# A change to a kernel

A Trainium2 kernel in Tile. Each change is traced through the code before it is run; then its result is given, and at the end why.

## The inputs

From the reference program:

~~~python
kernel_name = 'mk_sandwich_d1_jaxref_r4_62c996'
~~~

The reference program's inputs, by name, type and shape:

~~~text
L0_attn_video: float32 [8, 512, 256]
L0_attn_Wq: float32 [256, 256]
L0_attn_bq: float32 [256]
L0_attn_Wk: float32 [256, 256]
L0_attn_bk: float32 [256]
L0_attn_Wv: float32 [256, 256]
L0_attn_bv: float32 [256]
L0_attn_Wo: float32 [256, 256]
L0_attn_bo: float32 [256]
L0_attn_proj: float32 [64, 16]
L0_attn_W1: float32 [1024, 256]
L0_attn_b1: float32 [1024]
L0_attn_W2: float32 [256, 1024]
L0_attn_b2: float32 [256]
L0_attn_g2: float32 [256]
L0_attn_be2: float32 [256]
L0_attn_g3: float32 [256]
L0_attn_be3: float32 [256]
L0_ffn_gate_w: float32 [8, 256]
L0_ffn_ln_w: float32 [256]
L0_ffn_ln_b: float32 [256]
L0_ffn_fc1s: float32 [8, 1024, 256]
L0_ffn_b1s: float32 [8, 1024]
L0_ffn_fc2s: float32 [8, 256, 1024]
L0_ffn_b2s: float32 [8, 256]
~~~

## The kernel

This version passes the check below. Parts that the changes do not touch are left out, as marked.

~~~python
from contextlib import ExitStack
import concourse.bass as bass
import concourse.tile as tile
from concourse import bass_isa, mybir
from concourse.bass import ts
from concourse.masks import make_identity
from concourse._compat import with_exitstack
F32 = mybir.dt.float32
BF = mybir.dt.bfloat16
I32 = mybir.dt.int32
AF = mybir.ActivationFunctionType
ALU = mybir.AluOpType
AX = mybir.AxisListType
PSUM = bass.MemoryType.PSUM
# ... lines 15 to 18 left out
def performer_moe_kernel(
# ... lines 20 to 30 left out
    cols: bass.AP,
# ... lines 32 to 36 left out
):
    nc = tc.nc
    P = 128
    T, D = x_in.shape
    NB, NT = 8, 4
    NC = T // P
    TB = NT * P
    KD = D // P
    H, DH, M = 16, 16, 64
    HC = H // KD
    FF = w1.shape[1]
    NF = FF // P
    E = gw.shape[1]
    CAP = T // E
    NJ = CAP // P
    XG = D + E + 1
    NORM = DH ** -0.25
    RATIO = M ** -0.5
    EPS_K = 1e-4
    LN_EPS = 1e-5
    const = ctx.enter_context(tc.tile_pool(name="const", bufs=1))
# ... lines 58 to 72 stand in the diff
    nc.gpsimd.iota(mod_i, pattern=[[-1, P]], base=P, channel_multiplier=1)
    nc.vector.tensor_scalar(mod_i, mod_i, E - 1, None, ALU.bitwise_and)
    same = sp.tile([P, P], BF, name="same")
    nc.vector.tensor_scalar(same, mod_i, 0.0, None, ALU.is_equal)
    before = sp.tile([P, P], BF, name="before")
    nc.gpsimd.affine_select(
        out=before, in_=same, compare_op=ALU.is_gt, fill=0.0,
        base=0, pattern=[[1, P]], channel_multiplier=-1,
    )
    ones_w = sp.tile([P, 2 * P], BF, name="ones_w")
    nc.gpsimd.memset(ones_w, 1.0)
    one_c = sp.tile([P, 1], F32, name="one_c")
    nc.gpsimd.memset(one_c, 1.0)
    pcol = sp.tile([P, 1], F32, name="pcol")
    nc.gpsimd.iota(
        pcol, pattern=[[0, 1]], base=0, channel_multiplier=1,
        allow_small_or_imprecise_dtypes=True,
    )
    ccol = sp.tile([P, NC, NJ], BF, name="ccol")
    nc.gpsimd.iota(
# ... lines 93 to 98 stand in the diff
        allow_small_or_imprecise_dtypes=True,
    )
    def row(i):
        return rows_sb[:, i, :]
    def row_n(i, n):
        return rows_sb[:, i : i + 1, :].to_broadcast([P, n, D])
    def ln_stats(src, n, tag):
        st = small.tile([P, n, 6], F32, tag="st", name=f"st_{tag}")
# ... lines 107 to 113 stand in the diff
        return mv, rs
    def plain(dst, src, mv, rs, i):
        nc.vector.tensor_scalar(
            dst, src, mv[:, i, 0:1], rs[:, i : i + 1], ALU.subtract, ALU.mult
        )
    def affine(dst, src, mv, rs, i, gi, bi):
        nc.vector.scalar_tensor_tensor(
            dst, src, mv[:, i, 0:1], row(gi), ALU.subtract, ALU.mult
# ... lines 122 to 127 stand in the diff
        for i in range(n):
            plain(dst[:, i, :], src[:, i, :], mv, rs, i)
        return mv, rs
    def ln_affine(dst, src, n, gi, bi, tag):
        mv, rs = ln_stats(src, n, tag)
        for i in range(n):
            affine(dst[:, i, :], src[:, i, :], mv, rs, i, gi, bi)
    def transposed(pool, dst, src, tag):
        for c in range(KD):
            pt = pool.tile([P, TB], F32, tag="mm", name=f"pt_{tag}_{c}")
            for t in range(NT):
                nc.tensor.transpose(pt[:, ts(t, P)], src[:, t, ts(c, P)], ident)
            nc.scalar.copy(dst[:, c, :], pt)
    with ExitStack() as attn:
        ps_px = attn.enter_context(tc.tile_pool(name="ps_px", bufs=2, space=PSUM))
        ps_mm = attn.enter_context(tc.tile_pool(name="ps_mm", bufs=3, space=PSUM))
        ps_sm = attn.enter_context(tc.tile_pool(name="ps_sm", bufs=1, space=PSUM))
        wp = attn.enter_context(tc.tile_pool(name="w", bufs=1))
        a2 = attn.enter_context(tc.tile_pool(name="a2", bufs=2))
        a1 = attn.enter_context(tc.tile_pool(name="a1", bufs=1))
        x0s = {}
        def load_x(b):
            x0 = a2.tile([P, NT, D], F32, tag="x0", name=f"x0_{b}", bufs=4)
            nc.sync.dma_start(
                x0, x_in[b * TB : (b + 1) * TB, :].rearrange("(t p) d -> p t d", p=P)
            )
            x0s[b] = x0
        wq_sb = wp.tile([P, KD, D], F32, name="wq_sb")
        wk_sb = wp.tile([P, KD, D], F32, name="wk_sb")
        wv_sb = wp.tile([P, KD, D], F32, name="wv_sb")
        wo_sb = wp.tile([P, KD, D], F32, name="wo_sb")
        w1_sb = wp.tile([P, KD, FF], F32, name="w1_sb")
        w2_sb = wp.tile([P, NF, D], F32, name="w2_sb")
        gw_sb = wp.tile([P, KD, E], F32, name="gw_sb")
        pj = wp.tile([P, HC, M], F32, name="pj")
        nc.gpsimd.memset(pj, 0.0)
        nc.sync.dma_start(wk_sb, wk.rearrange("(c p) o -> p c o", p=P))
        nc.sync.dma_start(wq_sb, wq.rearrange("(c p) o -> p c o", p=P))
        nc.scalar.dma_start(cols_sb, cols)
        for h in range(HC):
            nc.scalar.dma_start(pj[h * DH : (h + 1) * DH, h, :], projT)
        nc.vector.tensor_scalar(pj, pj, NORM, None, ALU.mult)
        nc.sync.dma_start(wv_sb, wv.rearrange("(c p) o -> p c o", p=P))
# ... lines 171 to 178 left out
        hsel = wp.tile([P, HC], F32, name="hsel")
        nc.gpsimd.memset(hsel, 0.5 * NORM * NORM)
        nc.gpsimd.affine_select(
            out=hsel, in_=hsel, compare_op=ALU.is_ge, fill=0.0,
            base=0, pattern=[[-DH, HC]], channel_multiplier=1,
        )
        nc.gpsimd.affine_select(
            out=hsel, in_=hsel, compare_op=ALU.is_ge, fill=0.0,
            base=DH - 1, pattern=[[DH, HC]], channel_multiplier=-1,
        )
        v_augs, ctxs = [], []
        for i in range(2):
            va = wp.tile([P, NT, H, DH + 1], F32, name=f"v_aug{i}")
            nc.gpsimd.memset(va, 1.0)
            v_augs.append(va)
            cb = wp.tile([P, H // 2, 2, DH + 1], F32, name=f"ctxb{i}")
            nc.gpsimd.memset(cb, 0.0)
            ctxs.append(cb)
        def project(b, xnT, w_sb, col, tag):
            qT = a1.tile([P, KD, TB], F32, tag=f"{tag}T", name=f"{tag}T_{b}")
            sq = a1.tile([P, KD, TB], F32, tag="sq", name=f"sq{tag}_{b}")
            for c in range(KD):
                pq = ps_mm.tile([P, TB], F32, tag="mm", name=f"p{tag}_{b}_{c}")
                for kc in range(KD):
                    nc.tensor.matmul(
                        pq, w_sb[:, kc, ts(c, P)], xnT[:, kc, :],
                        start=(kc == 0), stop=(kc == KD - 1),
                    )
                nc.vector.tensor_scalar(
                    qT[:, c, :], pq, cols_sb[:, col + c : col + c + 1], None, ALU.add
                )
                nc.scalar.activation(sq[:, c, :], qT[:, c, :], AF.Square)
            pd = ps_sm.tile([P, NT, H], F32, tag="sm", name=f"pd{tag}_{b}")
            for t in range(NT):
                for c in range(KD):
                    nc.tensor.matmul(
                        pd[:, t, c * HC : (c + 1) * HC], sq[:, c, ts(t, P)], hsel,
                        start=True, stop=True,
                    )
            diag = small.tile([P, NT, H], F32, tag=f"diag{tag}", name=f"diag{tag}_{b}", bufs=2)
# ... lines 219 to 225 left out
        def raw_features(qT, t, tag):
            pxs = ps_px.tile([P, 2, KD, HG, M], F32, tag="px", name=tag)
            for c in range(KD):
                for g in range(2):
                    gs = slice(g * 64, (g + 1) * 64)
                    nc.tensor.matmul(
                        pxs[:, g, c, :, :].rearrange("p h m -> p (h m)"),
                        qT[gs, c, ts(t, P)],
# ... lines 234 to 237 left out
        xns, r1s, hTs = {}, {}, {}
        def normalise(b):
            load_x(b)
            xn = a2.tile([P, NT, D], F32, tag="xn", name=f"xn_{b}")
            ln_plain(xn, x0s[b], NT, f"a{b}")
            xns[b] = xn
        def attention(b):
            v_aug, ctxb = v_augs[b % 2], ctxs[b % 2]
            xn = xns.pop(b)
            xnT = a1.tile([P, KD, TB], F32, tag="xnT", name=f"xnT_{b}")
            transposed(ps_mm, xnT, xn, f"x{b}")
            nc.gpsimd.tensor_tensor(xn, xn, row_n(BO, NT), ALU.add)
# ... lines 250 to 254 left out
            kp = a1.tile([P, NT, H, M], F32, tag="kp", name=f"kp_{b}")
            mxk = small.tile([P, NT, H], F32, tag="mxk", name=f"mxk_{b}", bufs=2)
            for t in range(NT):
                pxs = raw_features(kT, t, f"pxk_{b}_{t}")
                for g in range(2):
                    nc.vector.tensor_reduce(
                        head_cols(mxk[:, t, :], g), pxs[:, g, :, :, :], AX.X, ALU.max
# ... lines 262 to 268 left out
            mxt = small.tile([P, H], F32, tag="mxt", name=f"mxt_{b}", bufs=2)
            nc.vector.tensor_reduce(mxt, mxk.rearrange("p t h -> p h t"), AX.X, ALU.max)
            mxa = small.tile([P, H], F32, tag="mxa", name=f"mxa_{b}", bufs=2)
            nc.gpsimd.partition_all_reduce(mxa, mxt, P, bass_isa.ReduceOp.max)
            nstab = small.tile([P, H], F32, tag="nstab", name=f"nstab_{b}", bufs=2)
            nc.vector.tensor_scalar(nstab, mxa, -1.0, None, ALU.mult)
            for t in range(NT):
                pv = ps_mm.tile([P, D], F32, tag="mm", name=f"pv_{b}_{t}")
                for kc in range(KD):
                    nc.tensor.matmul(
                        pv, xnT[:, kc, ts(t, P)], wv_sb[:, kc, :],
                        start=(kc == 0), stop=(kc == KD - 1),
                    )
                nc.vector.tensor_tensor(
# ... lines 283 to 285 left out
                    ALU.add,
# ... lines 287 to 289 left out
            def contexts(pairs):
                for hp in pairs:
                    for h in (2 * hp, 2 * hp + 1):
                        nc.scalar.activation(
                            kp[:, :, h, :], kp[:, :, h, :], AF.Exp, bias=nstab[:, h : h + 1]
# ... lines 295 to 308 left out
            r1 = a2.tile([P, NT, D], F32, tag="r1", name=f"r1_{b}", bufs=3)
            r1s[b] = r1
            qds, qpTs, ats = {}, {}, {}
            def features(t):
                qd = a2.tile([P, H, M], F32, tag="qd", name=f"qd_{b}_{t}")
                pxs = raw_features(qT, t, f"pxq_{b}_{t}")
                for g in range(2):
                    sh = small.tile([P, KD, HG], F32, tag="sh", name=f"sh_{b}_{t}_{g}")
                    nc.vector.tensor_reduce(sh, pxs[:, g, :, :, :], AX.X, ALU.max)
                    nc.vector.tensor_tensor(sh, sh, head_cols(diagq[:, t, :], g), ALU.add)
# ... lines 319 to 325 left out
            def turned(t):
                qd = qds.pop(t)
                qpT = a2.tile([P, H // 2, P], F32, tag="qpT", name=f"qpT_{b}_{t}")
                for g in range(2):
                    pt = ps_mm.tile([P, 4, P], F32, tag="mm", name=f"ptq_{b}_{t}_{g}")
                    for i in range(4):
                        hp = 4 * g + i
                        nc.tensor.transpose(
                            pt[:, i, :],
                            qd[:, 2 * hp : 2 * hp + 2, :].rearrange("p h m -> p (h m)"),
                            ident,
                        )
                    nc.scalar.activation(
                        qpT[:, 4 * g : 4 * g + 4, :], pt, AF.Copy,
                        bias=RATIO * EPS_K, scale=RATIO,
                    )
                qpTs[t] = qpT
            def read(t):
                qpT = qpTs.pop(t)
                po = ps_sm.tile([P, H, DH + 1], F32, tag="sm", name=f"po_{b}_{t}")
# ... lines 346 to 352 left out
                rden = small.tile([P, H], F32, tag="rden", name=f"rden_{b}_{t}")
                nc.vector.reciprocal(rden, po[:, :, DH])
                at = a2.tile([P, H, DH], F32, tag="at", name=f"at_{b}_{t}")
                nc.vector.tensor_tensor(
                    at, po[:, :, 0:DH], rden.unsqueeze(2).to_broadcast([P, H, DH]), ALU.mult
                )
                ats[t] = at
            def projected(t):
                at = ats.pop(t)
                pt = ps_mm.tile([P, KD, P], F32, tag="mm", name=f"pta_{b}_{t}")
                for c in range(KD):
                    nc.tensor.transpose(
                        pt[:, c, :],
                        at[:, c * HC : (c + 1) * HC, :].rearrange("p h d -> p (h d)"),
                        ident,
                    )
                atT = a2.tile([P, KD, P], F32, tag="atT", name=f"atT_{b}_{t}")
                nc.scalar.copy(atT, pt)
                pw = ps_mm.tile([P, D], F32, tag="mm", name=f"pw_{b}_{t}")
# ... lines 372 to 375 left out
                nc.vector.tensor_tensor(r1[:, t, :], pw, xn[:, t, :], ALU.add)
            half = H // 4
            for step in range(NT + 3):
# ... lines 379 to 384 left out
                if step == 1:
                    for g in range(2):
                        gs = slice(g * M, (g + 1) * M)
# ... lines 388 to 395 left out
                if step == 2 and b + 1 < NB:
                    normalise(b + 1)
                yield
        def mlp(b):
            r1 = r1s[b]
            ln_affine(r1, r1, NT, G2, BE2, f"b{b}")
            xaT = a1.tile([P, KD, TB], F32, tag="xaT", name=f"xaT_{b}")
            transposed(ps_mm, xaT, r1, f"a{b}")
            nc.gpsimd.tensor_tensor(r1, r1, row_n(B2, NT), ALU.add)
            yield
            hT = a1.tile([P, NF, TB], F32, tag="hT", name=f"hT_{b}")
            hTs[b] = hT
            for f in range(NF):
                ph = ps_mm.tile([P, TB], F32, tag="mm", name=f"ph_{b}_{f}")
                for c in range(KD):
                    nc.tensor.matmul(
                        ph, w1_sb[:, c, ts(f, P)], xaT[:, c, :],
                        start=(c == 0), stop=(c == KD - 1),
                    )
                nc.scalar.activation(
                    hT[:, f, :], ph, AF.Relu, bias=cols_sb[:, C_B1 + f : C_B1 + f + 1]
                )
                yield
            if b == NB - 1:
                return
            for t in range(NT):
                pw = ps_mm.tile([P, D], F32, tag="mm", name=f"pm_{b}_{t}")
                for f in range(NF):
                    nc.tensor.matmul(
                        pw, hT[:, f, ts(t, P)], w2_sb[:, f, :],
                        start=(f == 0), stop=(f == NF - 1),
                    )
                nc.vector.tensor_tensor(r1[:, t, :], pw, r1[:, t, :], ALU.add)
                yield
        def chosen_from(b, pl):
            lm = small.tile([P, NT], F32, tag="lm", name=f"lm_{b}")
            nc.vector.tensor_reduce(lm, pl, AX.X, ALU.max)
            ex = small.tile([P, NT, E], F32, tag="ex", name=f"ex_{b}")
            nc.vector.tensor_tensor(
                ex, pl, lm.unsqueeze(2).to_broadcast([P, NT, E]), ALU.subtract
            )
            nc.scalar.activation(ex, ex, AF.Exp)
            es = small.tile([P, NT], F32, tag="es", name=f"es_{b}")
            nc.vector.tensor_reduce(es, ex, AX.X, ALU.add)
            nc.vector.reciprocal(es, es)
            sb = scores[:, :, 2 * b : 2 * b + 2, :].rearrange("p k c e -> p c k e")
            nc.vector.tensor_tensor(
                sb, ex.rearrange("p (c k) e -> p c k e", k=2),
                es.rearrange("p (c k) -> p c k", k=2).unsqueeze(3).to_broadcast([P, 2, 2, E]),
                ALU.mult,
            )
            return sb
        def rescale(b, mv, rs, n, t0, sg):
            v2 = small.tile([P, n], F32, tag="v2", name=f"v2_{b}_{t0}")
            nc.gpsimd.tensor_tensor(v2, rs, rs, ALU.mult)
            nc.gpsimd.tensor_tensor(v2, v2, mv[:, :, 1], ALU.mult)
            nc.gpsimd.tensor_scalar(v2, v2, LN_EPS, None, ALU.add)
            nc.gpsimd.tensor_tensor(sg[:, t0 : t0 + n, 0], v2, mhalf[:, :n], ALU.pow)
        def store_inputs(b, xf, sg, sb):
            nc.gpsimd.tensor_copy(
                sg[:, :, 1 : 1 + E].rearrange("p (c k) e -> p c k e", k=2), sb
            )
# ... lines 458 to 470 stand in the diff
                nc.tensor.matmul(
                    pl[:, t, :], xfT[:, c, ts(t, P)], gw_sb[:, c, :],
                    start=(c == 0), stop=(c == KD - 1),
                )
        def gate(b):
            x0, r1 = x0s.pop(b), r1s.pop(b)
# ... lines 477 to 483 stand in the diff
            xf = a1.tile([P, NT, D], F32, tag="xf", name=f"xf_{b}", bufs=2)
            sg = small.tile([P, NT, E + 1], F32, tag="sg", name=f"sg_{b}", bufs=2)
            mv, rs = ln_plain(xf, x1b, NT, f"e{b}")
            rescale(b, mv, rs, NT, 0, sg)
            store_tokens(b, xf)
            yield
            xfT = a1.tile([P, KD, TB], F32, tag="xfT", name=f"xfT_{b}")
            transposed(ps_mm, xfT, xf, f"f{b}")
            pl = ps_sm.tile([P, NT, E], F32, tag="sm", name=f"pl_{b}")
            for t in range(NT):
                logits(xfT, pl, t)
            store_inputs(b, xf, sg, chosen_from(b, pl))
# ... lines 496 to 502 stand in the diff
            pl = ps_sm.tile([P, NT, E], F32, tag="sm", name=f"pl_{b}")
            pws, lns = {}, {}
            def product(t):
                pws[t] = ps_mm.tile([P, D], F32, tag="mm", name=f"pm_{b}_{t}")
                for f in range(NF):
                    nc.tensor.matmul(
                        pws[t], hT[:, f, ts(t, P)], w2_sb[:, f, :],
                        start=(f == 0), stop=(f == NF - 1),
                    )
            def first(t):
                tt = slice(t, t + 1)
                nc.vector.tensor_tensor(r1[:, t, :], pws.pop(t), r1[:, t, :], ALU.add)
                lns["c", t] = ln_stats(r1[:, tt, :], 1, f"c{b}_{t}")
            def second(t):
                tt = slice(t, t + 1)
                mv, rs = lns.pop(("c", t))
# ... lines 519 to 532 stand in the diff
                nc.scalar.copy(xfT[:, :, ts(t, P)], pt)
                if t > 0:
                    logits(xfT, pl, t - 1)
            for t in range(NT):
                product(t)
# ... lines 538 to 549 stand in the diff
            store_x1(b, x1b)
            for t in range(NT):
                mv, rs = lns.pop(("e", t))
                rescale(b, mv, rs, 1, t, sg)
            store_inputs(b, xf, sg, sb)
        normalise(0)
        for b in range(NB + 1):
            steps = [attention(b)] if b < NB else []
            steps += [mlp(b - 1)] if 0 <= b - 1 < NB else []
            steps += [gate(b - 2)] if 0 <= b - 2 < NB else []
            while steps:
                steps = [s for s in steps if next(s, s) is not s]
        with tc.manual_schedule():
            last(NB - 1)
    order = ctx.enter_context(ExitStack())
    order.enter_context(tc.manual_schedule())
    rp = ctx.enter_context(tc.tile_pool(name="rp", bufs=1))
    ep = ctx.enter_context(tc.tile_pool(name="ep", bufs=2))
    ps_mm = ctx.enter_context(tc.tile_pool(name="ps_me", bufs=4, space=PSUM))
    ps_tr = ctx.enter_context(tc.tile_pool(name="ps_tr", bufs=2, space=PSUM))
    ps_sm = ctx.enter_context(tc.tile_pool(name="ps_se", bufs=2, space=PSUM))
    def load_expert(e):
        w1e = ep.tile([P, KD, FF], F32, tag="w1e", name=f"w1e_{e}")
        nc.sync.dma_start(w1e, f1[e].rearrange("(c p) o -> p c o", p=P))
        w2e = ep.tile([P, NF, D], F32, tag="w2e", name=f"w2e_{e}")
        nc.sync.dma_start(w2e, f2[e].rearrange("(c p) o -> p c o", p=P))
        return w1e, w2e
    W = 2 * P
    pT = ps_tr.tile([P, 2, P], F32, tag="tr", name="pT")
    for k in range(2):
        nc.tensor.transpose(
# ... lines 581 to 591 stand in the diff
        b2s_sb.rearrange("p e d -> p (e d)"),
        b2s.rearrange("e d -> (e d)").partition_broadcast(P),
    )
    hb_i = rp.tile([P, W], I32, tag="kb", name="hb_i", bufs=2)
    nc.vector.tensor_scalar(hb_i, pTf.bitcast(I32), 15, None, ALU.logical_shift_right)
    kh = rp.tile([P, W], F32, tag="kh", name="kh")
    nc.vector.tensor_copy(kh, hb_i)
    kl = rp.tile([P, W], F32, name="kl")
    khs = rp.tile([P, W], F32, tag="kb", name="khs", bufs=2)
    def low_bits():
        lb_i = rp.tile([P, W], I32, tag="kb", name="lb_i", bufs=2)
        nc.vector.tensor_scalar(lb_i, pTf.bitcast(I32), 0x7FFF, None, ALU.bitwise_and)
        yield
        nc.vector.tensor_copy(kl, lb_i)
        yield
        nc.vector.tensor_scalar(khs, kh, 32768.0, None, ALU.mult)
        yield
    def largest(keys, tag, beside):
        u = one_c
        for i in range(15):
            scale = 2.0 ** -(14 if i == 0 else 15 - i)
            junk = rp.tile([P, W], BF, tag="junk", name=f"junk_{tag}{i}")
            cnt = small.tile([P, 1], BF, tag="cnt", name=f"cnt_{tag}{i}")
            with nc.allow_low_precision(reason="whole numbers up to 256"):
                nc.vector.scalar_tensor_tensor(
                    junk, keys, scale, u.to_broadcast([P, W]), ALU.mult, ALU.is_ge,
                    accum_out=cnt,
                )
            pt = ps_sm.tile([P, 1], F32, tag="sm", name=f"ptot_{tag}{i}")
            nc.tensor.matmul(pt, same, cnt, start=True, stop=True)
            eb = small.tile([P, 1], F32, tag="eb", name=f"eb_{tag}{i}")
            nc.vector.tensor_scalar(
                eb, u, 1.0 if i == 0 else 2.0, -0.5, ALU.mult, ALU.add
            )
            next(beside, None)
            un = small.tile([P, 1], F32, tag="un", name=f"un_{tag}{i}")
            nc.vector.scalar_tensor_tensor(un, pt, CAP - 0.5, eb, ALU.is_ge, ALU.add)
# ... lines 629 to 631 left out
    hs = small.tile([P, 1], F32, tag="hs", name="hs")
    nc.vector.tensor_scalar(hs, uh, -0.5, 32768.0, ALU.add, ALU.mult)
    kc = rp.tile([P, W], F32, tag="kh", name="kc")
    nc.vector.scalar_tensor_tensor(kc, khs, hs, kl, ALU.subtract, ALU.add)
    ul = largest(kc, "l", iter(()))
    tl_ = small.tile([P, 1], F32, tag="thl", name="thl")
    nc.vector.tensor_scalar(tl_, ul, -0.5, None, ALU.add)
    above = rp.tile([P, W], BF, name="above")
    nc.vector.tensor_scalar(above, kc, tl_, None, ALU.is_gt)
    at_thr = rp.tile([P, W], BF, name="at_thr")
    nc.vector.tensor_scalar(at_thr, kc, tl_, None, ALU.is_equal)
    rk = rp.tile([P, 2, W], F32, name="rk")
    nc.vector.tensor_tensor_scan(rk[:, 0, :], ones_w, above, 0.0, ALU.mult, ALU.add)
    nc.vector.tensor_tensor_scan(rk[:, 1, :], ones_w, at_thr, 0.0, ALU.mult, ALU.add)
    cn = small.tile([P, 2], BF, tag="cn", name="cn")
    nc.vector.tensor_copy(cn, rk[:, :, W - 1])
    po = ps_sm.tile([P, 2], F32, tag="sm", name="poff")
    nc.tensor.matmul(po, before, cn, start=True, stop=False)
    nc.tensor.matmul(po[:, 1:2], same, cn[:, 0:1], start=False, stop=True)
    for i, mask in enumerate((above, at_thr)):
        nc.vector.scalar_tensor_tensor(
            rk[:, i, :], rk[:, i, :], po[:, i : i + 1], mask, ALU.add, ALU.mult
        )
    val = rp.tile([P, 2, P], F32, name="val")
    nc.vector.tensor_tensor(
        val.rearrange("p k t -> p (k t)"), rk[:, 0, :], rk[:, 1, :], ALU.add
    )
    pv = ps_tr.tile([P, 2, NC // 2, E], F32, tag="tr", name="pslot")
    for k in range(2):
        nc.tensor.transpose(
            pv[:, k, :, :].rearrange("p c e -> p (c e)"), val[:, k, :], ident
        )
    slot_i = rp.tile([P, E, NC], I32, name="slot_i")
    nc.vector.tensor_scalar(
        slot_i.rearrange("p e q -> p q e"), pv.rearrange("p k c e -> p (k c) e"),
        -1.0, None, ALU.add,
    )
    hi_i = rp.tile([P, E, NC], I32, name="hi_i")
    nc.vector.tensor_scalar(hi_i, slot_i, 7, None, ALU.arith_shift_right)
    hi = rp.tile([P, E, NC], BF, name="hi")
    nc.vector.tensor_copy(hi, hi_i)
    lo_i = rp.tile([P, E, NC], I32, name="lo_i")
    nc.vector.tensor_scalar(lo_i, slot_i, P - 1, None, ALU.bitwise_and)
    lo = rp.tile([P, E, NC], BF, name="lo")
    nc.vector.tensor_copy(lo, lo_i)
    hots, idxs = {}, {}
    def mark(e, lo_e):
        num = ep.tile([P, NC, 2, NJ], BF, tag="num", name=f"num_{e}")
        nc.vector.tensor_tensor(
            num[:, :, 0, :], hi[:, e, :].unsqueeze(2).to_broadcast([P, NC, NJ]), jcol,
            ALU.is_equal,
        )
        nc.vector.tensor_tensor(num[:, :, 1, :], num[:, :, 0, :], ccol, ALU.mult)
        nc.vector.tensor_scalar(num[:, :, 0, :], num[:, :, 0, :], pcol, None, ALU.mult)
        hot = ep.tile([P, P, NC], BF, tag="hot", name=f"hot_{e}", bufs=1)
        for h in range(2):
            q = slice(h * NC // 2, (h + 1) * NC // 2)
            nc.vector.tensor_tensor(
                hot[:, :, q], lo_e[:, q].unsqueeze(1).to_broadcast([P, P, NC // 2]),
                lane[:, :, q], ALU.is_equal,
            )
        hots[e] = hot, num
    def number(e):
        hot, num = hots.pop(e)
        pi = ps_sm.tile([P, 2, NJ], F32, tag="sm", name=f"pi_{e}")
        for q in range(NC):
            nc.tensor.matmul(
                pi.rearrange("p a j -> p (a j)"), hot[:, :, q],
                num[:, q, :, :].rearrange("p a j -> p (a j)"),
                start=(q == 0), stop=(q == NC - 1),
            )
        tl = small.tile([P, NJ], F32, tag="tl", name=f"tl_{e}")
        nc.vector.tensor_scalar(tl, pi[:, 1, :], float(P), None, ALU.mult)
        idx = rp.tile([P, NJ], I32, name=f"idx_{e}")
        nc.vector.tensor_tensor(idx, pi[:, 0, :], tl, ALU.add)
        idxs[e] = idx
    def rows_of(dst, table, idx, j):
        this = nc.gpsimd.indirect_dma_start(
            out=dst, out_offset=None, in_=table[:, :],
            in_offset=bass.IndirectOffsetOnAxis(ap=idx[:, j : j + 1], axis=0),
            bounds_check=T - 1, oob_is_err=True,
        )
        behind(table, this)
    scattered = {}
    apart = rp.tile([1, 1], F32, name="apart")
    def scatter(table, e, j, src, op=None):
        kw = {} if op is None else {"compute_op": op}
        nc.gpsimd.memset(apart, 0.0)
        this = nc.gpsimd.indirect_dma_start(
            out=table[:, :],
            out_offset=bass.IndirectOffsetOnAxis(ap=idxs[e][:, j : j + 1], axis=0),
# ... lines 723 to 792 stand in the diff
            rows_o[e] = ep.tile([P, NJ, D], F32, tag="o", name=f"o_{e}")
        o, w2e, hT, g = rows_o[e][:, j, :], ws[e][1], hTs[e], ggs[e][:, j : j + 1]
        pw = ps_mm.tile([P, D], F32, tag="mm", name=f"pwe_{e}_{j}")
        for f in range(NF):
            nc.tensor.matmul(
                pw, hT[:, f, ts(j, P)], w2e[:, f, :], start=(f == 0), stop=(f == NF - 1)
            )
# ... lines 800 to 919 stand in the diff
    from concourse.bass_utils import run_bass_kernel_spmd
    a = {k.removeprefix("L0_"): np.asarray(v) for k, v in inputs.items()}
    def by_partition(v):
        return v.reshape(-1, 128).T
    arrays = {
        "x_in": a["attn_video"].reshape(-1, 256),
        "wq": a["attn_Wq"].T,
        "wk": a["attn_Wk"].T,
        "wv": a["attn_Wv"].T,
        "wo": a["attn_Wo"].T,
        "projT": a["attn_proj"].T,
        "w1": a["attn_W1"].T,
        "w2": a["attn_W2"].T,
        "rows": np.stack(
            [a["attn_" + n] for n in ("bv", "bo", "b2", "g2", "be2", "g3", "be3")]
        ),
        "cols": np.concatenate(
            [by_partition(a["attn_" + n]) for n in ("bq", "bk", "b1")]
            + [by_partition(a["ffn_" + n]) for n in ("b1s", "ln_w", "ln_b")],
            axis=1,
        ),
        "gw": a["ffn_gate_w"].T,
# ... lines 942 to 948 left out
    args = [
# ... lines 950 to 952 left out
    args.append(
        nc.dram_tensor("out_0", arrays["in_x_in"].shape, F32, kind="ExternalOutput").ap()
    )
    with tile.TileContext(nc) as tc:
        performer_moe_kernel(tc, *args)
    r = run_bass_kernel_spmd(nc, [arrays], core_ids=[0])
    return r.results[0]["out_0"].reshape(shape)
~~~

## The check

Each version is built for the chip and then run in the instruction-level simulator with its race detector on. The run must end, and the outputs must be finite and agree with the reference within bounds. A version can fail by a data race, a semaphore race, a deadlock, NaN or inf, wrong values, a read of memory that it has not written, or a refusal by the build. The simulator fills memory that was never written with NaN and refuses most reads of bytes that still belong to an earlier tile. Tile gives a tile its slot at its first write; tiles of one tag take their slots in the order in which the code first writes them, while other ready work may be reordered; a deadlock over slots is found when the kernel is built.

## Change 1, to the kernel above

~~~diff
--- before.py
+++ after.py
@@ -58,15 +58,13 @@
     small = ctx.enter_context(tc.tile_pool(name="small", bufs=4))
     dram = ctx.enter_context(tc.tile_pool(name="dram", bufs=1, space=DRAM))
     xg = dram.tile([T, XG], F32, name="xg")
-    acc = dram.tile([T, D], F32, name="acc")
-    x1d = dram.tile([T, D], F32, name="x1d")
+    acc = dram.tile([T, 2 * D], F32, name="acc")
     ident = const.tile([P, P], F32, name="ident")
     make_identity(nc, ident)
     mhalf = const.tile([P, NT], F32, name="mhalf")
     nc.gpsimd.memset(mhalf, -0.5)
     rows_sb = const.tile([P, 7, D], F32, name="rows_sb")
     cols_sb = const.tile([P, cols.shape[1]], F32, name="cols_sb")
-    x1 = const.tile([P, NC, D], F32, name="x1")
     scores = const.tile([P, 2, NC // 2, E], F32, name="scores")
     sp = ctx.enter_context(tc.tile_pool(name="sp", bufs=1))
     mod_i = sp.tile([P, P], I32, name="mod_i")
@@ -93,6 +91,11 @@
         ccol, pattern=[[1, 2], [2, NC // 2], [0, NJ]], base=0, channel_multiplier=0,
         allow_small_or_imprecise_dtypes=True,
     )
+    lane = sp.tile([P, P, NC], BF, name="lane")
+    nc.gpsimd.iota(
+        lane, pattern=[[1, P], [0, NC]], base=0, channel_multiplier=0,
+        allow_small_or_imprecise_dtypes=True,
+    )
     jcol = sp.tile([P, NC, NJ], BF, name="jcol")
     nc.gpsimd.iota(
         jcol, pattern=[[0, NC], [1, NJ]], base=0, channel_multiplier=0,
@@ -107,7 +110,7 @@
         mv = small.tile([P, n, 2], F32, tag="mv", name=f"mv_{tag}")
         rs = small.tile([P, n], F32, tag="rs", name=f"rs_{tag}")
         for i in range(n):
-            nc.vector.bn_stats(st[:, i, :], src[:, i, :])
+            nc.vector.bn_stats(st[:, i, :], src[:, i, 0:D])
             nc.vector.bn_aggr(mv[:, i, :], st[:, i, :])
         nc.gpsimd.tensor_scalar(rs, mv[:, :, 1], LN_EPS, None, ALU.add)
         nc.gpsimd.tensor_tensor(rs, rs, mhalf[:, :n], ALU.pow)
@@ -122,6 +125,14 @@
         )
         nc.vector.scalar_tensor_tensor(
             dst, dst, rs[:, i : i + 1], row(bi), ALU.mult, ALU.add
+        )
+    def shift(mv, rs, n, tag):
+        nb = small.tile([P, n], F32, tag="nb", name=f"nb_{tag}")
+        nc.vector.scalar_tensor_tensor(nb, mv[:, :, 0], -1.0, rs, ALU.mult, ALU.mult)
+        return nb
+    def on_scalar(dst, src, nb, rs, i):
+        nc.scalar.activation(
+            dst, src, AF.Identity, bias=nb[:, i : i + 1], scale=rs[:, i : i + 1]
         )
     def ln_plain(dst, src, n, tag):
         mv, rs = ln_stats(src, n, tag)
@@ -458,13 +469,13 @@
             rows_b = xg[b * TB : (b + 1) * TB, :].rearrange("(t p) d -> p t d", p=P)
             nc.sync.dma_start(rows_b[:, :, D:XG], sg)
         def store_tokens(b, xf):
-            for table in (acc, xg[:, 0:D]):
+            for table in (acc[:, 0:D], xg[:, 0:D]):
                 nc.sync.dma_start(
                     table[b * TB : (b + 1) * TB, :].rearrange("(t p) d -> p t d", p=P), xf
                 )
         def store_x1(b, x1b):
             nc.sync.dma_start(
-                x1d[b * TB : (b + 1) * TB, :].rearrange("(t p) d -> p t d", p=P), x1b
+                acc[b * TB : (b + 1) * TB, D:].rearrange("(t p) d -> p t d", p=P), x1b
             )
         def logits(xfT, pl, t):
             for c in range(KD):
@@ -477,7 +488,7 @@
             ln_affine(r1, r1, NT, G3, BE3, f"c{b}")
             yield
             ln_plain(r1, r1, NT, f"d{b}")
-            x1b = x1[:, b * NT : (b + 1) * NT, :]
+            x1b = a1.tile([P, NT, D], F32, tag="x1", name=f"x1_{b}", bufs=2)
             nc.gpsimd.tensor_tensor(x1b, r1, x0, ALU.add)
             store_x1(b, x1b)
             yield
@@ -496,7 +507,7 @@
         def last(b):
             hT = hTs.pop(b)
             x0, r1 = x0s.pop(b), r1s.pop(b)
-            x1b = x1[:, b * NT : (b + 1) * NT, :]
+            x1b = a1.tile([P, NT, D], F32, tag="x1", name=f"x1_{b}", bufs=2)
             xf = a1.tile([P, NT, D], F32, tag="xf", name=f"xf_{b}", bufs=2)
             sg = small.tile([P, NT, E + 1], F32, tag="sg", name=f"sg_{b}", bufs=2)
             xfT = a1.tile([P, KD, TB], F32, tag="xfT", name=f"xfT_{b}")
@@ -519,14 +530,15 @@
                 affine(r1[:, t, :], r1[:, t, :], mv, rs, 0, G3, BE3)
                 lns["d", t] = ln_stats(r1[:, tt, :], 1, f"d{b}_{t}")
             def third(t):
+                mv, rs = lns.pop(("d", t))
+                on_scalar(r1[:, t, :], r1[:, t, :], shift(mv, rs, 1, f"d{b}_{t}"), rs, 0)
+            def fourth(t):
                 tt = slice(t, t + 1)
-                mv, rs = lns.pop(("d", t))
-                plain(r1[:, t, :], r1[:, t, :], mv, rs, 0)
                 nc.vector.tensor_tensor(x1b[:, t, :], r1[:, t, :], x0[:, t, :], ALU.add)
                 lns["e", t] = ln_stats(x1b[:, tt, :], 1, f"e{b}_{t}")
-            def fourth(t):
+            def fifth(t):
                 mv, rs = lns["e", t]
-                plain(xf[:, t, :], x1b[:, t, :], mv, rs, 0)
+                on_scalar(xf[:, t, :], x1b[:, t, :], shift(mv, rs, 1, f"e{b}_{t}"), rs, 0)
                 pt = ps_mm.tile([P, KD, P], F32, tag="mm", name=f"pt_f{b}_{t}")
                 for c in range(KD):
                     nc.tensor.transpose(pt[:, c, :], xf[:, t, ts(c, P)], ident)
@@ -538,12 +550,14 @@
             first(0)
             second(0)
             for t in range(1, NT):
+                third(t - 1)
                 first(t)
-                third(t - 1)
+                fourth(t - 1)
                 second(t)
-                fourth(t - 1)
+                fifth(t - 1)
             third(NT - 1)
             fourth(NT - 1)
+            fifth(NT - 1)
             logits(xfT, pl, NT - 1)
             sb = chosen_from(b, pl)
             store_tokens(b, xf)
@@ -581,11 +595,6 @@
             pT[:, k, :], scores[:, k, :, :].rearrange("p c e -> p (c e)"), ident
         )
     pTf = pT.rearrange("p k t -> p (k t)")
-    lane = rp.tile([P, P, NC], BF, name="lane")
-    nc.gpsimd.iota(
-        lane, pattern=[[1, P], [0, NC]], base=0, channel_multiplier=0,
-        allow_small_or_imprecise_dtypes=True,
-    )
     ws = {0: load_expert(0)}
     b2s_sb = rp.tile([P, E, D], F32, name="b2s_sb")
     nc.sync.dma_start(
@@ -723,70 +732,70 @@
             in_=src, in_offset=None,
             bounds_check=T - 1, oob_is_err=True, **kw,
         )
-        group, those = scattered.setdefault(table.name, (e, []))
-        if group != e:
+        groups = scattered.setdefault(table.name, {})
+        if e not in groups:
             behind(table, this)
-            those = []
-        for other in those:
+        for other in groups.setdefault(e, []):
             tc.declare_no_dep(this.ins, other.ins, reason="different rows")
-        scattered[table.name] = e, those + [this]
-    def behind(table, this):
-        for other in scattered.get(table.name, (None, []))[1]:
+        groups[e].append(this)
+        return this
+    def behind(table, this, e=None):
+        groups = scattered.get(table.name, {})
+        for other in groups.get(max(groups, default=0) if e is None else e, []):
             tc.add_manual_dep(
                 this.ins, other.ins.name,
                 mybir.DependencyInfo(mybir.DependencyClass.Sync, mybir.DependencyReason.DATA),
                 reason="each tile of a scatter has rows of its own",
             )
-    ys, yTs, ggs, zgs, x1gs, hTs, phs, zs, lns, rows_o = {}, {}, {}, {}, {}, {}, {}, {}, {}, {}
+    ys, yTs, ggs, zgs, hTs, zs, lns, rows_o = {}, {}, {}, {}, {}, {}, {}, {}
+    L0 = E - 3
+    loads = []
     def gather(e, js=range(NJ)):
         if e not in ys:
             ys[e] = ep.tile([P, NJ, XG], F32, tag="y", name=f"y_{e}")
         for j in js:
             rows_of(ys[e][:, j, :], xg, idxs[e], j)
-    def gather_x1(e, js=range(NJ)):
-        if e not in x1gs:
-            x1gs[e] = ep.tile([P, NJ, D], F32, tag="x1g", name=f"x1g_{e}")
-        for j in js:
-            rows_of(x1gs[e][:, j, :], x1d, idxs[e], j)
-    def gather_sum(e, js=range(NJ)):
-        if e not in zgs:
-            zgs[e] = ep.tile([P, NJ, D], F32, tag="zg", name=f"zg_{e}")
-        for j in js:
+    def gather_sum(e):
+        zgs[e] = ep.tile([P, NJ, 2 * D], F32, tag="zg", name=f"zg_{e}")
+        for j in range(NJ):
             rows_of(zgs[e][:, j, :], acc, idxs[e], j)
     def normalised(e, js=range(NJ)):
         y = ys[e]
-        if e not in ggs:
-            ggs[e] = small.tile([P, NJ], F32, tag="gg", name=f"gg_{e}")
         for j in js:
             nc.vector.tensor_scalar(
                 y[:, j, 0:D], y[:, j, 0:D], y[:, j, D : D + 1], None, ALU.mult
             )
-            nc.vector.tensor_copy(ggs[e][:, j : j + 1], y[:, j, D + 1 + e : D + 2 + e])
-    def turn(e):
-        y = ys.pop(e)
-        yT = ep.tile([P, KD, CAP], F32, tag="yT", name=f"yT_{e}")
-        yTs[e] = yT
+    def keep_scores(e):
+        ggs[e] = small.tile([P, NJ], F32, tag="gg", name=f"gg_{e}")
+        nc.vector.tensor_copy(ggs[e], ys[e][:, :, D + 1 + e])
+    def turn(e, js=range(NJ)):
+        y = ys[e]
+        if e not in yTs:
+            yTs[e] = ep.tile([P, KD, CAP], F32, tag="yT", name=f"yT_{e}")
+        w = len(js) * P
         for c in range(KD):
-            pt = ps_tr.tile([P, CAP], F32, tag="tr", name=f"pt_y{e}_{c}")
-            for j in range(NJ):
-                nc.tensor.transpose(pt[:, ts(j, P)], y[:, j, ts(c, P)], ident)
+            pt = ps_tr.tile([P, w], F32, tag="tr", name=f"pt_y{e}_{c}_{js[0]}")
+            for i, j in enumerate(js):
+                nc.tensor.transpose(pt[:, ts(i, P)], y[:, j, ts(c, P)], ident)
             nc.scalar.activation(
-                yT[:, c, :], pt, AF.Identity,
+                yTs[e][:, c, js[0] * P : js[0] * P + w], pt, AF.Identity,
                 bias=cols_sb[:, C_LNB + c : C_LNB + c + 1],
                 scale=cols_sb[:, C_LNW + c : C_LNW + c + 1],
             )
-    def hidden(e, f):
-        if f == 0:
+    def hidden(e, f, cols=slice(0, CAP)):
+        if e not in hTs:
             hTs[e] = ep.tile([P, NF, CAP], F32, tag="hTe", name=f"hTe_{e}")
         w1e, yT = ws[e][0], yTs[e]
-        ph = ps_mm.tile([P, CAP], F32, tag="mm", name=f"phe_{e}_{f}")
+        ph = ps_mm.tile(
+            [P, cols.stop - cols.start], F32, tag="mm", name=f"phe_{e}_{f}_{cols.start}"
+        )
         for c in range(KD):
             nc.tensor.matmul(
-                ph, w1e[:, c, ts(f, P)], yT[:, c, :], start=(c == 0), stop=(c == KD - 1)
+                ph, w1e[:, c, ts(f, P)], yT[:, c, cols], start=(c == 0), stop=(c == KD - 1)
             )
         col = C_B1S + e * NF + f
         nc.scalar.activation(
-            hTs[e][:, f, :], ph, AF.Gelu_apprx_tanh, bias=cols_sb[:, col : col + 1]
+            hTs[e][:, f, cols], ph, AF.Gelu_apprx_tanh, bias=cols_sb[:, col : col + 1]
         )
     def weighted(e, j):
         if j == 0:
@@ -800,120 +809,140 @@
         nc.scalar.activation(o, pw, AF.Copy, scale=g)
         nc.vector.scalar_tensor_tensor(o, b2s_sb[:, e, :], g, o, ALU.mult, ALU.add)
     def add_rows(e, j):
-        scatter(acc, e, j, rows_o[e][:, j, :], ALU.add)
+        this = scatter(acc, e, j, rows_o[e][:, j, :], ALU.add)
+        for load in loads:
+            tc.declare_no_dep(
+                this.ins, load.ins, reason="what this adds to is written over in the result"
+            )
     def load_z(b):
-        zs[b] = ep.tile([P, NT, D], F32, tag="z", name=f"z_{b}", bufs=4)
+        zs[b] = ep.tile([P, NT, 2 * D], F32, tag="z", name=f"z_{b}", bufs=3)
         this = nc.sync.dma_start(
             zs[b], acc[b * TB : (b + 1) * TB, :].rearrange("(t p) d -> p t d", p=P)
         )
-        behind(acc, this)
-    def stats(key, t, n):
-        mv, rs = ln_stats(t, n, f"z{key}")
-        lns[key] = mv, rs
-    def apply(key, t, n, part=None):
-        if part in (None, 0):
-            mv, rs = lns[key]
-            nb = small.tile([P, n], F32, tag="nb", name=f"nb_{key}")
-            nc.vector.scalar_tensor_tensor(nb, mv[:, :, 0], -1.0, rs, ALU.mult, ALU.mult)
-            lns[key] = nb, rs
-        nb, rs = lns[key]
-        for i in range(n) if part is None else range(part * n // 2, (part + 1) * n // 2):
-            nc.scalar.activation(
-                t[:, i, :], t[:, i, :], AF.Identity,
-                bias=nb[:, i : i + 1], scale=rs[:, i : i + 1],
-            )
+        behind(acc, this, L0 - 1)
+        for e in range(L0, E):
+            for other in scattered[acc.name].get(e, []):
+                tc.declare_no_dep(
+                    this.ins, other.ins, reason="what that adds to is written over in the result"
+                )
+        loads.append(this)
     def S(b):
-        stats(b, zs[b], NT)
-    def A(b, part):
-        apply(b, zs[b], NT, part)
-    def X(b, eng):
+        lns[b] = ln_stats(zs[b], NT, f"z{b}")
+    def A(b, ts_=range(NT)):
+        if ts_[0] == 0:
+            mv, rs = lns[b]
+            lns[b] = shift(mv, rs, NT, f"z{b}"), rs
+        z, (nb, rs) = zs[b], lns[b]
+        for t in ts_:
+            on_scalar(z[:, t, 0:D], z[:, t, 0:D], nb, rs, t)
+    def X(b):
         z = zs.pop(b)
-        eng.tensor_tensor(z, z, x1[:, b * NT : (b + 1) * NT, :], ALU.add)
+        nc.vector.tensor_tensor(z[:, :, 0:D], z[:, :, 0:D], z[:, :, D:], ALU.add)
         nc.sync.dma_start(
-            out[b * TB : (b + 1) * TB, :].rearrange("(t p) d -> p t d", p=P), z
-        )
+            out[b * TB : (b + 1) * TB, :].rearrange("(t p) d -> p t d", p=P), z[:, :, 0:D]
+        )
+    def sum_rows(e, j):
+        zj = zgs[e][:, j, 0:D]
+        nc.vector.tensor_tensor(zj, zj, rows_o[e][:, j, :], ALU.add)
+    def SR(e):
+        lns["r", e] = ln_stats(zgs[e], NJ, f"r{e}")
+    def AR(e, js=range(NJ)):
+        if js[0] == 0:
+            mv, rs = lns["r", e]
+            lns["r", e] = shift(mv, rs, NJ, f"r{e}"), rs
+        z, (nb, rs) = zgs[e], lns["r", e]
+        for j in js:
+            on_scalar(z[:, j, 0:D], z[:, j, 0:D], nb, rs, j)
+    def XR(e):
+        z = zgs[e]
+        nc.vector.tensor_tensor(z[:, :, 0:D], z[:, :, 0:D], z[:, :, D:], ALU.add)
+    def finish_row(e, j):
+        mv, rs = lns.pop(("r", e, j))
+        zj = zgs[e][:, j, :]
+        plain(zj[:, 0:D], zj[:, 0:D], mv, rs, 0)
+        nc.vector.tensor_tensor(zj[:, 0:D], zj[:, 0:D], zj[:, D:], ALU.add)
+    def put_rows(e, js=range(NJ)):
+        for j in js:
+            scatter(out, e, j, zgs[e][:, j, 0:D])
     mark(0, lo[:, 0, :])
     number(0)
     gather(0)
     lo1 = rp.tile([P, NC], BF, name="lo1")
     nc.gpsimd.tensor_copy(lo1, lo[:, 1, :])
-    normalised(0)
-    turn(0)
+    halves = (range(0, NJ // 2), range(NJ // 2, NJ))
+    for js in halves:
+        normalised(0, js)
+        turn(0, js)
+    keep_scores(0)
     ws[1] = load_expert(1)
-    DV, PO = nc.vector, nc.gpsimd
-    A1, A2 = E - 2, E - 1
     beside = {}
-    def at(e, f, *fns):
-        beside.setdefault((e, f), []).extend(fns)
-    n = lambda fn, *a: (lambda: fn(*a))
-    at(0, 0, n(mark, 1, lo1))
-    at(0, 3, n(number, 1))
-    at(0, 4, n(gather, 1))
-    at(0, 8, n(normalised, 1))
+    def at(e, f, fn, *args):
+        beside.setdefault((e, f), []).append(lambda: fn(*args))
+    at(0, 0, mark, 1, lo1)
+    at(0, 3, number, 1)
+    at(0, 4, gather, 1)
+    at(0, 8, normalised, 1)
+    at(0, 8, keep_scores, 1)
     for e in range(2, E):
-        at((e - 2) // 2 if e > 2 else 0, 9 if e % 2 == 0 else 3, n(mark, e, lo[:, e, :]))
-        at((e - 2) // 2 if e > 2 else 0, 10 if e % 2 == 0 else 6, n(number, e))
-        at(e - 1, 0, n(gather, e))
-        at(e - 1, 5, n(normalised, e))
+        k = (e - 2) // 2 if e > 2 else 0
+        at(k, 9 if e % 2 == 0 else 3, mark, e, lo[:, e, :])
+        at(k, 10 if e % 2 == 0 else 6, number, e)
+        at(e - 1, 0, gather, e)
+        at(e - 1, 5, normalised, e)
+        at(e - 1, 5, keep_scores, e)
     for e in range(1, E):
-        at(e - 1, 9, n(turn, e))
+        at(e - 1, 9, turn, e)
         if e + 1 < E:
             at(e, 0, lambda e=e: ws.__setitem__(e + 1, load_expert(e + 1)))
-    at(A1 - 1, 5, n(gather_x1, A1))
-    at(A1 - 2, 5, n(gather_x1, A2))
-    at(A1, 1, n(gather_sum, A1), *[n(load_z, b) for b in range(4)])
-    at(A2, 1, n(gather_sum, A2))
-    at(A1, 4, n(S, 0))
-    at(A1, 6, n(S, 1), n(A, 0, 0))
-    at(A1, 7, n(A, 0, 1))
-    at(A1, 8, n(X, 0, PO), n(load_z, 4), n(S, 2), n(A, 1, None))
-    at(A1, 9, n(X, 1, DV), n(load_z, 5))
-    at(A1, 10, n(A, 2, None), n(S, 3))
-    at(A1, 11, n(X, 2, PO), n(load_z, 6), n(A, 3, None))
-    at(A2, 0, n(X, 3, DV), n(load_z, 7), n(S, 4))
-    at(A2, 2, n(S, 5), n(A, 4, 0))
-    at(A2, 3, n(A, 4, 1))
-    at(A2, 4, n(X, 4, PO), n(S, 6), n(A, 5, 0))
-    at(A2, 5, n(A, 5, 1), n(X, 5, DV))
-    at(A2, 6, n(S, 7), n(A, 6, 0))
-    at(A2, 7, n(A, 6, 1), n(X, 6, PO))
-    def sum_rows(e, j):
-        zj = zgs[e][:, j, :]
-        nc.vector.tensor_tensor(zj, zj, rows_o[e][:, j, :], ALU.add)
-    def finish_rows(e, j):
-        mv, rs = lns.pop((e, j))
-        zj = zgs[e][:, j, :]
-        plain(zj, zj, mv, rs, 0)
-        nc.vector.tensor_tensor(zj, zj, x1gs[e][:, j, :], ALU.add)
-    for j in range(NJ):
-        at(A1, 8 + j, n(sum_rows, A1, j))
-        at(A2, j * 2, lambda j=j: stats((A1, j), zgs[A1][:, j : j + 1, :], 1))
-        at(A2, j * 2 + 1, n(finish_rows, A1, j))
-    at(A2, 8, n(A, 7, None), n(X, 7, DV))
+    for e in range(L0, E):
+        at(e, 1, gather_sum, e)
+        for j in range(NJ):
+            at(e, 8 + j, sum_rows, e, j)
+    for b in range(3):
+        at(L0, 1, load_z, b)
+    a, b, c = L0, L0 + 1, L0 + 2
+    plan = [
+        (a, 6, S, 0), (a, 8, S, 1), (a, 9, A, 0), (a, 10, X, 0), (a, 10, load_z, 3),
+        (a, 10, A, 1), (a, 10, S, 2), (a, 11, X, 1), (a, 11, load_z, 4), (a, 11, A, 2),
+        (b, 0, X, 2), (b, 0, load_z, 5), (b, 0, S, 3), (b, 2, A, 3, range(0, 2)),
+        (b, 3, A, 3, range(2, 4)), (b, 3, S, 4), (b, 5, X, 3), (b, 5, load_z, 6),
+        (b, 6, SR, a),
+        (b, 8, A, 4), (b, 8, S, 5), (b, 9, X, 4), (b, 9, load_z, 7), (b, 9, A, 5),
+        (b, 10, AR, a), (b, 10, X, 5), (b, 10, S, 6), (b, 11, A, 6), (b, 11, XR, a),
+        (c, 0, X, 6), (c, 0, S, 7), (c, 2, A, 7, range(0, 2)), (c, 3, A, 7, range(2, 4)),
+        (c, 3, SR, b), (c, 4, X, 7), (c, 5, AR, b, range(0, 2)), (c, 6, AR, b, range(2, 4)),
+        (c, 7, XR, b), (c, 8, put_rows, a), (c, 9, put_rows, b),
+    ]
+    for item in plan:
+        at(*item)
     for e in range(E):
-        for f in range(NF):
-            hidden(e, f)
-            for fn in beside.get((e, f), []):
-                fn()
+        if e == 0:
+            for js in halves:
+                for f in range(NF):
+                    hidden(e, f, slice(js[0] * P, (js[-1] + 1) * P))
+                    if js[0] > 0:
+                        for fn in beside.get((e, f), []):
+                            fn()
+        else:
+            for f in range(NF):
+                hidden(e, f)
+                for fn in beside.get((e, f), []):
+                    fn()
         for j in range(NJ):
             weighted(e, j)
-            if e < A2:
+            if e < E - 1:
                 add_rows(e, j)
-            else:
-                sum_rows(e, j)
-                stats((e, j), zgs[e][:, j : j + 1, :], 1)
             for fn in beside.get((e, 8 + j), []):
                 fn()
-            if e == A2:
-                if j == 1:
-                    for i in range(NJ):
-                        scatter(out, A1, i, zgs[A1][:, i, :])
-                if j >= 1:
-                    finish_rows(e, j - 1)
-                    scatter(out, e, j - 1, zgs[e][:, j - 1, :])
+            if e == E - 1:
+                if j > 0:
+                    finish_row(e, j - 1)
+                    if j == NJ - 1:
+                        put_rows(e, range(j))
+                lns["r", e, j] = ln_stats(zgs[e][:, j : j + 1, :], 1, f"r{e}_{j}")
         ws.pop(e)
-    finish_rows(A2, NJ - 1)
-    scatter(out, A2, NJ - 1, zgs[A2][:, NJ - 1, :])
+    finish_row(E - 1, NJ - 1)
+    put_rows(E - 1, range(NJ - 1, NJ))
 def kernel(**inputs):
     import numpy as np
     import concourse.bacc as bacc
~~~

### Trace

1. The hunks, in order.
- DRAM `acc` widens to `[T, 2 * D]`; `x1d` and the resident `x1` go.
- `lane` moves from `rp` to `sp`.
- `bn_stats` reads `src[:, i, 0:D]`.
- New `shift` (tag "nb") and `on_scalar`.
- `store_tokens` writes `acc[:, 0:D]`; `store_x1` writes `acc[..., D:]`.
- `x1b` becomes tag "x1", bufs=2, in `gate` and `last`.
- `last` splits into five stages.
- `scattered` keeps a list per expert; `behind` takes `e`.
- "zg" and "z" (bufs=3) widen to `2 * D`; `keep_scores` splits off; `turn` and `hidden` work in halves for expert 0.
- `add_rows` and `load_z` declare no dependency for experts from `L0`.
- New plan; three last experts finish from `zgs`.

2. Numbers. D = 256, T = NB·TB = 4096, NC = 32, KD = 2. The transpose `(c e)` of `[NC // 2, E]` into the 128 partitions of `pT` gives E = 8. CAP = 512, NJ = 4, L0 = 5; a, b, c = 5, 6, 7. Slots 0..7 follow `hidden` and `8 + j` follow `weighted`, so NF = 8 and FF = 1024.

3. Space. In the attention phase `x1` (32 KiB per partition) goes; `lane` (128·32·2 = 8 KiB) and "x1" (2 × 4 KiB) come: 16 KiB less. In the expert phase `x1` (32), "x1g" (8) go; "zg" grows 8 → 16, "z" 16 → 24; `lane` only changes pool: 24 KiB less. PSUM: the half-width `pt` and `ph` are 256 fp32, within one bank.

4. `last`. For each t the order is first, second, third, fourth, fifth: t=0 runs first, second, then third(0), fourth(0), fifth(0) in trip 1; t=3 ends after the loop. `on_scalar` computes src·rs + (−mean·rs), equal to `plain`; Identity with `[P,1]` scale and bias already stands in `turn`. Peak live "mv": in trip t, d(t−1), c(t), e(t−1), d(t). The four ("e", t) pairs are popped later for `rescale`, which reads `mv` and `rs`. Does tag "rs" (4 slots) jam? Order: c0, d0, c1, e0, d1, c2, e1, d2, c3, e2, d3, e3. e0, e1, e2 stay live; at d3, c3 is read by `affine` in second(3) before its `ln_stats`, so c3 frees: e0, e1, e2, d3. e3 comes in fourth(3), after third(3) has read d3. At e2 the live set is e0, e1, c3 and d2, whose last reader third(2) is already written. Four slots suffice.

5. Who writes `acc[:, D:]`? `store_x1` in `gate` for b = 0..6 and in `last` for 7, so every row has both halves before the expert phase. In `gate` the "x1" slot frees after the store and `ln_plain`; nothing later reads it.

6. The scatter into the widened table. `add_rows` passes `rows_o[e][:, j, :]`, shape [128, 256], while `scatter` names `out=table[:, :]`, now [4096, 512]. Previously both rows were 256 wide. Two questions follow: does the build accept unequal row widths, and does index i land at i·512 with 256 elements? The Trainium skill does not say; the row step of axis 0 of `acc` is 512, and the source carries 256 elements per partition, which fits columns 0:D. The lines of `indirect_dma_start` that decide it are not printed. This stays open as a risk of refusal.

7. Scatter order on `acc`. The first tile of each expert goes `behind` the highest group so far, the previous expert: for e=0, `groups.get(0, [])` is empty. Tiles j=1..3 are declared free of their own group. Are they ordered after all tiles of e−1? No explicit edge is drawn, and no declaration removes one either. The old code had the same shape: `behind` only on the group change. That alone proves nothing; the timing of the gather matters for e ≥ 5, where `rows_of` calls `behind(table, this)` on the Pool queue before add_rows(e). For e < 5 the four `gather(e+1)` DMAs sit between, and the j=0 wait on the Pool queue precedes the issue of j=1..3, a queue the Trainium skill ("PSUM — Partial Sum Buffer") lists as strict FIFO. So they issue after group e−1 has landed.

8. `gather_sum(e)` at (e,1): `scattered` holds groups up to e−1, so the gather waits for them all. `add_rows(e)` writes after the gather reads, with no declaration between them, so Tile keeps that edge. `zgs[5]` holds the sum of experts 0..4, `sum_rows` adds `rows_o[5]` at slots 8..11, each after `weighted(e, j)`. `zgs[6]` includes expert 5, `zgs[7]` includes 5 and 6.

9. The plain loads. `load_z(0..2)` at (5,1) wait on group 4; `add_rows(5, j)` is then declared free of them. `load_z(3)` at (5,10) is declared free of tiles (5,0..2), and (5,3) is declared free of it through `loads`. So accumulating scatters of experts 5 and 6 write `acc` rows while loads read them. Values: any row touched belongs to expert 5, 6 or 7's index set and is overwritten in `out` by `put_rows`; a torn row is still finite. Is the race new? In the passing code `add_rows(A1=6)` ran after `load_z(0..3)` without a declaration, hence ordered, and `load_z(4)` at (A1,8) went `behind` the group. The new code is the first with an unordered read and write of the same bytes. The earlier `declare_no_dep` uses cover truly different rows; these cover the same rows. The Trainium skill ("DMA: Bandwidth & Descriptors") states that nothing orders DMAs across the engines but the completion semaphore.

10. Is any accidental order present? `load_z(3)` needs z's slot, freed by `X(0)`'s store, which depends on A(0) on ScalarE after `weighted(5,1)`. `add_rows(5,0)` issues on Pool after `weighted(5,0)`; its completion is awaited first by `gather_sum(6)` or `add_rows(6,0)`, and by `rows_o`'s slot reuse at `weighted(7,0)`. None lies on the path to `load_z(3)`. That load reads rows 1536..2047, all columns; `add_rows(5,0..3)` writes 512 chosen rows out of 4096, about 64 of them in that block. Read and accumulate of the same DRAM bytes, no wait either way.

11. Remaining places. Tag "z": 3 slots, each `load_z(b+3)` directly follows `X(b)`. Tag "zg", 2 slots: `zgs[5]` is written at (5,1), `zgs[6]` at (6,1), `zgs[7]` at (7,1). `zgs[5]` is last read by `put_rows(a)` at (7,8). So `gather_sum(7)` needs a slot that frees only after a scatter written later on the same Pool queue, and this region is under `order.enter_context(tc.manual_schedule())`. Can `put_rows(5)` finish without `zgs[7]`? By data it needs XR(5) at (6,11) and the `out` stores up to X(7) at (7,4), none using `zgs[7]`. In written order, though, it stands behind the stalled gather on the FIFO Pool queue. `zgs[e] = ep.tile([P, NJ, 2 * D], F32, tag="zg", ...)` has no `bufs`, and `ep` has `bufs=2`. The old code held only two such tiles. The same manual order puts the gather first, so the wait is a cycle.

12. Weighing. The three live "zg" tiles in two slots form a cycle under the manual schedule, found at build and met before any run; it dissolves only if the Pool scatter is moved ahead. The unordered `acc` accesses of steps 9–10 come second, at run time; the width mismatch of step 6 is a lesser risk of refusal. The forecast is a deadlock over the "zg" slots.

Verdict before the run: it deadlocks (chance of passing: 14 in 100).

### Result

The version deadlocked.

~~~text
DeadlockException: Deadlock detected!
Tile zg_7_7023 (needed by I-7026, InstDMACopy from kernel.py::718) is waiting for a slot of tag 'zg' of pool 'ep' (bufs=2); all of that tag's slots are held by zg_5_6550, zg_6_6785.
If the tiles on a line above must be live at the same time, raise bufs= for their tag or give some of them another tag.
  line 985, in kernel: with tile.TileContext(nc) as tc:
~~~

## Trying a fix

Step 11 found this fault. zg_7_7023 is the tile that `gather_sum(7)` first writes. Both slots (bufs=2) belong to zg_5_6550 and zg_6_6785, still read by `put_rows` at (7,8) and (7,9). All three must live together, so tag "zg" needs three slots.

~~~diff
--- before.py
+++ after.py
@@ -757,5 +757,5 @@
             rows_of(ys[e][:, j, :], xg, idxs[e], j)
     def gather_sum(e):
-        zgs[e] = ep.tile([P, NJ, 2 * D], F32, tag="zg", name=f"zg_{e}")
+        zgs[e] = ep.tile([P, NJ, 2 * D], F32, tag="zg", name=f"zg_{e}", bufs=3)
         for j in range(NJ):
             rows_of(zgs[e][:, j, :], acc, idxs[e], j)
~~~

Only experts 5, 6 and 7 create a "zg" tile, so with three slots none waits for another. The third slot costs 4·512·4 bytes, 8 KiB per partition, out of the 24 KiB that step 3 finds freed in the expert phase. The main risk is hidden until now: the loads and accumulating scatters on `acc` that steps 9 and 10 leave unordered may be reported as a race. Chance of passing: 66 in 100.

The patched version failed with a data race.

~~~text
RaceCondition: Single-core race (core 0)
WRITE(acc_64) without proper synchronization with prior op READ(acc_64) that updates DMAHW1_49 to 160, but this WRITE only waited on DMAHW1_49 >= 144. Both are SDMA packets (numbered per (queue, engine) ring, over the whole run, in the order their producers registered them): prior is packets on HWDGE queue of SP (qSPDynamicHW) engines 0,1,2,3,4,5,6,7,8,9,10,11,12,13,14,15 (#62 on engine 0); current is packet #52 on SWDGE queue 0 (qPoolDynamic) engine 8: different DMA queues, and nothing but a waited semaphore orders packets across queues. Remedy: wait the earlier DMA's semaphore before issuing [cut]
[cut]
~~~

### A second try, on top of the first

The run shows that the slot fault is gone and that the race it hid, foreseen in steps 9 and 10, now shows. The message, whose end is cut, puts a WRITE of acc_64 on the Pool queue beside an earlier READ from the SP queue. That READ raises DMAHW1_49 to 160; the WRITE waits only for 144. The read is a load of `load_z`, the write a scatter of `add_rows`: its loop over `loads` removes Tile's edge, although both touch the same bytes. That these rows are overwritten in `out` later orders nothing. `load_z` makes the same slip the other way for experts from L0, where `behind(acc, this, L0 - 1)` waits only for group 4. Both declarations must go, and each load must wait for the newest group's tiles.

~~~diff
--- before.py
+++ after.py
@@ -750,5 +750,4 @@
     ys, yTs, ggs, zgs, hTs, zs, lns, rows_o = {}, {}, {}, {}, {}, {}, {}, {}
     L0 = E - 3
-    loads = []
     def gather(e, js=range(NJ)):
         if e not in ys:
@@ -810,9 +809,5 @@
         nc.vector.scalar_tensor_tensor(o, b2s_sb[:, e, :], g, o, ALU.mult, ALU.add)
     def add_rows(e, j):
-        this = scatter(acc, e, j, rows_o[e][:, j, :], ALU.add)
-        for load in loads:
-            tc.declare_no_dep(
-                this.ins, load.ins, reason="what this adds to is written over in the result"
-            )
+        scatter(acc, e, j, rows_o[e][:, j, :], ALU.add)
     def load_z(b):
         zs[b] = ep.tile([P, NT, 2 * D], F32, tag="z", name=f"z_{b}", bufs=3)
@@ -820,11 +815,5 @@
             zs[b], acc[b * TB : (b + 1) * TB, :].rearrange("(t p) d -> p t d", p=P)
         )
-        behind(acc, this, L0 - 1)
-        for e in range(L0, E):
-            for other in scattered[acc.name].get(e, []):
-                tc.declare_no_dep(
-                    this.ins, other.ins, reason="what that adds to is written over in the result"
-                )
-        loads.append(this)
+        behind(acc, this)
     def S(b):
         lns[b] = ln_stats(zs[b], NT, f"z{b}")
~~~

Each scatter into `acc` now keeps its edge to the loads before it, and each load waits for all tiles so far of the newest group, as in the passing kernel, which also loads between scatters. Every added wait points backward in written order, so no cycle arises; space is unchanged. The declarations left concern different rows of one expert. A further race over `out`, or wrong values from the wider rows, could still be hidden. Chance of passing: 82 in 100.

The patched version passed the check.

The runs bear out both faults in turn: the third slot ended the deadlock, and with the accesses to `acc` ordered the check passed, though the patched version was not run on a chip. The second patch gives up the overlap of the `acc` loads with the scatters of experts from `L0`, and keeps the rest. Only the WRITE-after-READ side was reported; the `load_z` hunk was not tested alone.

## Why change 1 failed

A slot frees after its tile's last access, so tiles live together need a slot each; the earlier kernel gathered sums only for `A1` and `A2`. The second rule is the one that step 9 cites: DMAs on different queues are ordered only by a waited semaphore. Before the change, the edges Tile drew and `behind` gave that order. Overwriting the result later does not supply it. Step 9 argues that the values would still come out right, and no run shown tests that; the check refuses the unordered accesses whatever the values.

On a chip. The build stops while the instructions are being ordered, so no program exists and nothing reaches a chip.

The trace in hindsight. Step 11 decided the first result, and steps 9 and 10 the second; step 12 ranked them rightly. Its claim that the cycle dissolves "only if the Pool scatter is moved ahead" is false: a third slot ended it with the order kept. Step 4's list of the peak live "mv" tiles is false as well: it leaves out the earlier ("e", t) pairs, which the same step then counts for "rs", and it keeps d(t−1), whose last reader is written before c(t). That manual order holds `put_rows` behind the gather was inferred, and the result fits it. Step 2 inferred E and NF; the tile names confirm `L0` = 5. The risk of step 6 did not come about: the patched version still scatters 256-wide rows into the 512-wide `acc`, and its values agree.

To carry over. When a change adds one more tile to a pool tag or moves a tile's last reader later, list each tile's first write and last read in written order and compare the peak number live with the tag's `bufs`. A peak above `bufs` is a deadlock only if the freeing reader in turn waits for the blocked writer, for example through data or, as under `tc.manual_schedule()`, because it is written later on the same queue. Where a change declares two DMAs independent, check that their bytes differ, that both only read, or that something else orders them; that a result is overwritten later does not order them.
